# Graph message passing with vector features, node update and normalization

A Trainium2 kernel in Tile, and a series of changes to it. Each change is traced through the code, then its result is given.

A front section loads node rows, edges and weights by DMA, turns the edge fields with the tensor engine, and writes a table of node rows to DRAM. The function `windowed` then walks over batches of edge tiles: source rows are gathered by indirect DMA, the tensor engine makes edge factors in PSUM, the vector engine multiplies them into messages, and one-hot matmuls sum the messages per group of destination windows. Finished node blocks pass through the update layers while later batches run, and partial output products are spilled to DRAM and loaded back near the end. Python lists of tasks, filled by `at(when, step, rank, fn, ...)` and carried out by `run`, fix the order in which each step issues its work. Semaphores and slot releases follow from the tracked reads and writes of each tile, and a few manual dependencies hold transfers behind matmuls.

## The inputs

The reference program's inputs, by name, type and shape:

~~~text
x: float32 [1250, 512]
src: int32 [40000]
dst: int32 [40000]
edge_attr_3: float32 [40000, 3]
edge_weight: float32 [40000]
L0_gnn_W1: float32 [128, 128]
L0_gnn_b1: float32 [128]
L0_gnn_W2: float32 [20, 384]
L0_gnn_b2: float32 [384]
L0_gnn_W3: float32 [128, 384]
L0_gnn_b3: float32 [384]
L0_gnn_U: float32 [128, 128]
L0_gnn_V: float32 [128, 128]
L0_gnn_Wu1: float32 [256, 128]
L0_gnn_bu1: float32 [128]
L0_gnn_Wu2: float32 [128, 384]
L0_gnn_bu2: float32 [384]
~~~

## The kernel

This version passes the check below. Parts that the changes do not touch are left out, as marked.

~~~python
import itertools
import math
from contextlib import ExitStack
import numpy as np
import concourse.bass as bass
import concourse.tile as tile
from concourse import mybir
from concourse._compat import with_exitstack
F32 = mybir.dt.float32
F16 = mybir.dt.float16
BF16 = mybir.dt.bfloat16
F32R = mybir.dt.float32r
I32 = mybir.dt.int32
AF = mybir.ActivationFunctionType
ALU = mybir.AluOpType
AX = mybir.AxisListType
PSUM = bass.MemoryType.PSUM
P = 128
C = 128
V = 3 * C
R_CUT = 1.4415
N_RBF = 20
EPS = 1e-05
MAGIC = 12582912.0
TWO_PI = float(np.nextafter(np.float32(2.0 * math.pi), np.float32(0.0)))
NORM = 0.5 * math.sqrt(2.0 / R_CUT)
FEAT = 32
BIAS_ROWS = 65
CARRY = 4
CHUNK = 512
TPC = CHUNK // P
CPG = 4
SHARE = 16
MARGIN = 8
WIN = SHARE + 2 * MARGIN
GSPAN = CPG * SHARE
REACH = GSPAN - SHARE + WIN
KEPT = P - 2 * MARGIN
LOW = 256
PARTS = 5
PACK = 4096.0
REC = 8
GROUP = 4
LEAD = 3
LAG = 2
def by_component(ap):
    return ap.rearrange("p (k c) -> p k c", k=3)
class Shared:
# ... lines 49 to 71 left out
):
# ... lines 73 to 75 left out
    NB = -(-n_nodes // P)
    tail = n_nodes - (NB - 1) * P
    NCH = -(-n_edges // CHUNK)
    NGR = -(-NCH // CPG)
    NCP = NGR * CPG
# ... lines 81 to 86 left out
    const = ctx.enter_context(tc.tile_pool(name="const", bufs=1))
    fields = ctx.enter_context(tc.tile_pool(name="fields", bufs=1))
    sh.counts = fields.tile([P, NB, NGR * GSPAN + REACH - GSPAN], F16, name="counts")
# ... lines 90 to 94 left out
    front = front_scope.enter_context(tc.tile_pool(name="front", bufs=1))
    ps_front = front_scope.enter_context(tc.tile_pool(name="ps_front", bufs=1, space=PSUM))
# ... lines 97 to 99 left out
    unfilled = full // 32 * 32
    def load_edges(t, ap, per=1):
        flat = ap if per == 1 else ap.rearrange("e k -> (e k)")
        n = full * CHUNK * per
        nc.sync.dma_start(t[:full, :], flat[:n].rearrange("(c e) -> c e", e=CHUNK * per))
        if rest:
            nc.sync.dma_start(
                t[full : full + 1, : rest * per], flat[n:].rearrange("(o e) -> o e", o=1)
            )
    def numbers(shape, pattern, base, step, name):
        t = const.tile(shape, F32, name=name)
# ... lines 111 to 115 left out
    def load(engine, ap, shape, name):
        t = const.tile(shape, F32, name=name)
        engine.dma_start(t, ap)
        return t
    ones = const.tile([P, P], F32)
    nc.vector.memset(ones, 1.0)
    warm = const.tile([P, 1], F32, name="warm")
    nc.vector.memset(warm, 0.0)
    def keep_warm(n):
        idle = ps_front.tile([P, 4 * P], F32, name="pp", bufs=4)
        for _ in range(n):
            nc.tensor.matmul(idle[:, :P], ones, ones, start=True, stop=True)
    keep_warm(12)
    bias_f = front.tile([BIAS_ROWS - 1 + 32, V + 2 * C], F32, name="bias_f")
    nc.vector.memset(bias_f, 0.0)
    sh.nodes = const.tile([P, NB * width], F32, name="nodes")
    sh.xt = sh.nodes.rearrange("p (b f) -> p b f", f=width)
    last = n_nodes + MARGIN - (NB - 1) * P
    nc.vector.memset(sh.xt[last // 32 * 32 :, NB - 1, :], 0.0)
    nc.vector.memset(sh.xt[:MARGIN, 0, :], 0.0)
    inside = SHARE * (NCP - 1) - MARGIN
    assert all(0 <= inside - (SHARE * c - MARGIN) < WIN for c in range(full, NCP))
    dst_r = front.tile([NCP, CHUNK], I32, name="dst_r")
    nc.gpsimd.memset(dst_r[unfilled:, :], inside)
    diff = front.tile([P, P], I32)
    nc.gpsimd.iota(diff, pattern=[[1, P]], base=0, channel_multiplier=-1)
    part = numbers([P, 1], [[0, 1]], 0, 1, "part")
    nc.gpsimd.memset(sh.src_r[unfilled:, :], 0.0)
    size = CPG * (V + 2 * C)
    sh.more = const.tile([P, 3 * size], F32, name="more")
# ... lines 146 to 149 left out
    def load_inner(engine, cols, b0):
        load_nodes(engine, sh, sh.xt, b0, min(b0 + 4, NB - 1), cols)
    def load_outer(engine, cols):
        for b in (0, NB - 1):
            load_nodes(engine, sh, sh.xt, b, b + 1, cols)
    of_s = slice(V, width)
    load_inner(nc.scalar, of_s, 1)
    sh.w1_sb = load(nc.sync, w1, [C, C], "w1_sb")
    load_inner(nc.scalar, of_s, 5)
    nc.scalar.activation(warm, warm, AF.Silu)
    for b0 in (1, 5):
        load_inner(nc.gpsimd, slice(0, V), b0)
    load_outer(nc.gpsimd, slice(0, V))
    sh.b1_sb = load(nc.sync, b1.rearrange("(p o) -> p o", o=1), [C, 1], "b1_sb")
    first_last = slice(0, 3, 2)
    three = bias_f.rearrange("(r q) f -> r q f", q=32)[:, 0, :]
    nc.sync.dma_start(three[:, :V], b3.rearrange("(o f) -> o f", o=1).to_broadcast([3, V]))
    sh.w3_sb = load(nc.sync, w3, [C, V], "w3_sb")
    load_outer(nc.sync, of_s)
    load_edges(dst_r, dst)
    load_edges(sh.src_r.bitcast(I32), src)
    ident = const.tile([P, P], F32)
    nc.vector.tensor_scalar(ident, diff, 0.0, None, op0=ALU.is_equal)
    sh.ones_r = const.tile([BIAS_ROWS, P], BF16, name="ones_r")
    nc.vector.tensor_copy(sh.ones_r, ones[:BIAS_ROWS, :])
    share = front.tile([NCP, 1], F32)
    nc.vector.tensor_scalar(
        share, part[:NCP, :], float(SHARE), float(-MARGIN), op0=ALU.mult, op1=ALU.add
    )
    w2_sb = const.tile([P, V], F32)
    nc.vector.memset(w2_sb, 0.0)
    row_i = front.tile([P, 1], I32)
    nc.vector.tensor_copy(row_i, part)
    nc.vector.tensor_scalar(row_i, row_i, -WIN, None, op0=ALU.bitwise_and)
    place = front.tile([P, 3], F32)
# ... lines 185 to 200 left out
    sh.sel = const.tile([P, 2, P], F32, name="sel")
    for k in range(2):
        nc.gpsimd.tensor_scalar(sh.sel[:, k, :], lane, place[:, k : k + 1], None, op0=ALU.is_equal)
    sh.number = const.tile([P, 2 * P], F16, name="number")
# ... lines 205 to 208 left out
    sh.basis = const.tile([P, TPC * CPG, FEAT], F32, name="basis")
    nc.gpsimd.memset(sh.basis[:, :, N_RBF:], 0.0)
    nc.gpsimd.memset(sh.basis[:, :, N_RBF], 1.0)
    sh.node_x = const.tile([P, width], F32, name="node_x")
    nc.gpsimd.memset(sh.node_x, 0.0)
    nc.gpsimd.memset(sh.att_r[unfilled:, :], 0.0)
    sh.shifts = const.tile([P, 16], F32, name="shifts")
    for k, shift in enumerate((MAGIC, -MAGIC, NORM, -0.5 + 0.5 / LOW, -0.5 + 0.5 / P)):
        nc.gpsimd.memset(sh.shifts[:, k : k + 1], shift)
    sh.ones, sh.ident, sh.lane, sh.part, sh.half_n = ones, ident, lane, part, half_n
    sh.carried = fields.tile([P, NGR, TPC * CPG, CARRY], F32, name="carried")
    sh.attr, sh.local = sh.carried[:, :, :, :3], sh.carried[:, :, :, 3]
    sh.weight = fields.tile([P, NGR, TPC * CPG], F32, name="weight")
    sh.src_i = fields.tile([P, NGR, TPC * CPG], I32, name="src_i")
    sh.src_f = fields.tile([P, NGR, TPC * CPG], F32, name="src_f")
    sh.table1 = tc.dram_tile([NB * P, V + 2 * C], F32, name="table1")
    sh.table2 = tc.dram_tile([NB * P, width], F32, name="table2")
    def by_tile(ps, t, col, per, to, bufs):
        turn_tiles(ps.tile([P, TPC, P], F32, name="tp", bufs=bufs), t, col, per, to)
# ... lines 228 to 236 left out
    sh.h_t = const.tile([C, NB * P], F32, name="h_t")
    by_block = sh.h_t.rearrange("c (b p) -> c b p", p=P)
    def turn_s(blocks):
        tp = ps_front.tile([P, 4 * P], F32, name="xs", bufs=2)
        for k, b in enumerate(blocks):
            nc.tensor.transpose(tp[:, k * P : (k + 1) * P], sh.xt[:, b, V:], ident)
        n = len(blocks) * P
        s_t = front.tile([C, 4 * P], F32, name="s_t", bufs=3)
        nc.scalar.copy(s_t[:, :n], tp[:, :n])
        return s_t[:, :n]
    def inner_layer(s_t, blocks):
        step = blocks[1] - blocks[0]
        hp = ps_front.tile([C, 4 * P], F32, name="pp", bufs=4)[:, : len(blocks) * P]
        nc.tensor.matmul(hp, sh.w1_sb, s_t, start=True, stop=True)
        nc.scalar.activation(
            by_block[:, blocks[0] : blocks[-1] + 1 : step, :],
            hp.rearrange("c (b p) -> c b p", p=P), AF.Silu, bias=sh.b1_sb,
        )
    sh.bias = const.tile([BIAS_ROWS, V + 2 * C], BF16, name="bias")
    def part_bias(engine, cols):
        left = bias_f[:BIAS_ROWS, cols]
        engine.tensor_copy(sh.bias[:, cols], left)
        engine.tensor_sub(left, left, sh.bias[:, cols])
        for row in range(32, BIAS_ROWS, 32):
            engine.tensor_copy(sh.bias[row : row + 1, cols], bias_f[row : row + 1, cols])
        low_row = slice(BIAS_ROWS - 1, BIAS_ROWS)
        engine.tensor_sub(
            sh.bias[low_row, cols], bias_f[low_row, cols], sh.bias[low_row, cols]
        )
# ... lines 266 to 270 left out
    def make_rows(blocks):
        for b in blocks:
            pp = ps_front.tile([P, 4 * P], F32, name="pp", bufs=4)[:, :V]
            nc.tensor.matmul(pp, sh.ones_r, sh.bias[:, :V], start=True, stop=False)
            nc.tensor.matmul(pp, by_block[:, b, :], sh.w3_sb, start=False, stop=True)
            table_row(nc, sh, pp, b, places_of_rows[b])
    assert NB == 10
    first_s, next_s = turn_s((1, 2, 3, 4)), turn_s((5, 6, 7, 8))
    inner_layer(first_s[:, : 2 * P], (1, 2))
    inner_layer(first_s[:, 2 * P :], (3, 4))
    part_bias(nc.vector, slice(0, V))
    local_r = front.tile([NCP, CHUNK], F32)
    nc.gpsimd.tensor_scalar(local_r, dst_r, share, None, op0=ALU.subtract)
    nc.gpsimd.tensor_scalar(sh.src_r, sh.src_r.bitcast(I32), float(MARGIN), None, op0=ALU.add)
    for i in range(GROUP):
        nc.gpsimd.dma_start(w2_sb[i * FEAT : i * FEAT + N_RBF, :], w2)
        nc.gpsimd.dma_start(
            w2_sb[i * FEAT + N_RBF : i * FEAT + N_RBF + 1, :], b2.rearrange("(o f) -> o f", o=1)
        )
    ends = front.tile([NCP, 2], F32)
    misses = front.tile([NCP, 1], F32)
    missed_i = fields.tile([1, 1], I32)
    missed = ps_front.tile([1, 1], F32)
    make_rows((1, 2))
    inner_layer(next_s, (5, 6, 7, 8))
    load_edges(sh.wgt_r, edge_weight)
    make_rows((3, 4))
    nc.vector.tensor_reduce(ends[:, 0:1], local_r, AX.X, ALU.min)
    rest_s = turn_s((0, 9))
    make_rows((5,))
    nc.vector.tensor_reduce(ends[:, 1:2], local_r, AX.X, ALU.max)
    inner_layer(rest_s, (0, 9))
    make_rows((6,))
    nc.vector.tensor_scalar(ends[:, 1:2], ends[:, 1:2], float(WIN - 1), None, op0=ALU.is_gt)
    nc.vector.scalar_tensor_tensor(
        misses, ends[:, 0:1], 0.0, ends[:, 1:2], op0=ALU.is_lt, op1=ALU.max
    )
    for h in range(2):
        nc.sync.dma_start(
            three[:, V + h * C : V + (h + 1) * C],
            bu2.rearrange("(h o c) -> h o c", o=1, c=C)[2 * h].to_broadcast([3, C]),
        )
    make_rows((7,))
    nc.tensor.matmul(missed, misses, ones[:NCP, 0:1], start=True, stop=True)
    make_rows((8,))
    nc.vector.tensor_copy(missed_i, missed)
    make_rows((0, 9))
    by_tile(ps_front, sh.src_r, 0, 1, sh.src_f, 1)
    by_tile(ps_front, sh.wgt_r, 0, 1, sh.weight, 1)
    by_tile(ps_front, local_r, 0, 1, sh.local, 1)
    nc.vector.tensor_copy(sh.src_i, sh.src_f)
    part_bias(nc.gpsimd, slice(V, V + 2 * C))
    load_edges(sh.att_r, edge_attr, 3)
    sh.u_sb = load(nc.sync, u, [C, C], "u_sb")
    sh.v_sb = load(nc.sync, v, [C, C], "v_sb")
# ... lines 326 to 336 left out
def places(sh, b):
    low = MARGIN if b == 0 else 0
    return low, min(P, sh.n_nodes + MARGIN - b * P), b * P - MARGIN + low
def by_sixteen(n):
    whole = n // 16 * 16
    return [(first, end) for first, end in ((0, whole), (whole, n)) if end > first]
def load_nodes(engine, sh, to, first, end, cols, at=0):
    low, high, node = places(sh, first)
    if end > first + 1:
        n = P * (end - first)
        engine.dma_start(
            to[:, first - at : end - at, cols],
            sh.x[node : node + n, cols].rearrange("(b p) f -> p b f", p=P),
        )
        return
    for i, j in by_sixteen(high - low):
        engine.dma_start(to[low + i : low + j, first - at, cols], sh.x[node + i : node + j, cols])
def turns(nc, rbf, r, half_n, n):
    ratio = rbf.tile([P, n], F32, name="ratio")
    nc.vector.tensor_scalar(ratio, r, 1.0 / R_CUT, 1.0, op0=ALU.mult, op1=ALU.min)
    turn = rbf.tile([P, n, N_RBF + 1], F32, name="turn")
# ... lines 358 to 363 left out
    whole = rbf.tile([P, n, N_RBF + 1], F32, name="whole")
# ... lines 365 to 367 left out
def waves(nc, rbf, turn, n):
    wave = rbf.tile([P, n, N_RBF + 1], F32, name="wave")
    nc.scalar.activation(wave, turn, AF.Sin, scale=TWO_PI)
    return wave
def damp(nc, rbf, r, wave, basis, n):
    inv = rbf.tile([P, n], F32, name="inv")
    nc.vector.reciprocal(inv, r)
    nc.vector.scalar_tensor_tensor(inv, r, R_CUT, inv, op0=ALU.is_lt, op1=ALU.mult)
    cut = rbf.tile([P, n], F32, name="cut")
# ... lines 377 to 383 left out
def second_table(tc, sh):
    nc = tc.nc
    NB, width, x1, ident = sh.NB, sh.width, sh.x1, sh.ident
    with tc.tile_pool(name="upd1", bufs=1) as one, tc.tile_pool(
        name="upd2", bufs=1
    ) as two, tc.tile_pool(name="ps_upd", bufs=1, space=PSUM) as ps_upd:
        vu = one.tile([P, NB, V], F32)
        vv = one.tile([P, NB, V], F32)
# ... lines 392 to 395 left out
        for b in range(NB):
            tp = ps_upd.tile([P, 4, P], F32, name="tp", bufs=2)
            for i in range(4):
                nc.tensor.transpose(tp[:, i, :], x1[:, b, i * C : (i + 1) * C], ident)
            x_t = two.tile([P, 3, P], F32)
            nc.vector.tensor_copy(x_t, tp[:, :3, :])
            nc.scalar.copy(s_t[:, b, :], tp[:, 3, :])
            vu_p = ps_upd.tile([P, 3, C], F32)
            vut_p = ps_upd.tile([C, 3, P], F32)
# ... lines 405 to 411 left out
            vu_t = two.tile([C, 3, P], F32)
            nc.vector.tensor_copy(vu_t, vut_p)
            vv_p = ps_upd.tile([P, 3, C], F32)
# ... lines 415 to 418 left out
            square = two.tile([P, V], F32)
# ... lines 420 to 424 left out
        for b in range(NB):
            np_ = ps_upd.tile([P, P], F32, name="tp", bufs=2)
            nc.tensor.transpose(np_, length[:, b, :], ident)
            n_t = two.tile([C, P], F32)
            nc.vector.tensor_copy(n_t, np_)
            hp = ps_upd.tile([C, P], F32)
            nc.tensor.matmul(hp, sh.wu1_sb[:, 0, :], n_t, start=True, stop=False)
            nc.tensor.matmul(hp, sh.wu1_sb[:, 1, :], s_t[:, b, :], start=False, stop=True)
            h_t = two.tile([C, P], F32)
            nc.scalar.activation(h_t, hp, AF.Silu, bias=sh.bu1_sb)
            sp = ps_upd.tile([P, 2, C], F32)
# ... lines 436 to 439 left out
            s13 = two.tile([P, 2, C], F32)
            nc.vector.tensor_add(s13, sp, sh.bu2_sb)
            row = two.tile([P, width], F32)
# ... lines 443 to 447 left out
            prod = two.tile([P, V], F32)
            nc.vector.tensor_mul(prod, row[:, :V], vv[:, b, :])
            dot = two.tile([P, C], F32)
# ... lines 451 to 455 left out
def normalize(tc, sh, pool, row, y, low, high, node):
    nc = tc.nc
    stats = pool.tile([P, 6], F32, name="stats")
    nc.vector.bn_stats(stats, row)
    moments = pool.tile([P, 2], F32, name="moments")
    nc.vector.bn_aggr(moments, stats)
    scale = pool.tile([P, 1], F32, name="scale")
# ... lines 463 to 470 left out
def first_table(tc, sh):
    nc = tc.nc
    NB = sh.NB
    with tc.tile_pool(name="node1", bufs=1) as one, tc.tile_pool(
        name="node2", bufs=2
    ) as two, tc.tile_pool(name="ps_node", bufs=2, space=PSUM) as ps_node:
        s_t = one.tile([C, NB * P], F32)
        h_t = one.tile([C, NB * P], F32)
        for b0 in range(0, NB, 4):
            n = min(4, NB - b0)
            cols = slice(b0 * P, (b0 + n) * P)
            tp = ps_node.tile([P, 4 * P], F32)
# ... lines 483 to 485 left out
            hp = ps_node.tile([C, 4 * P], F32)
            nc.tensor.matmul(hp[:, : n * P], sh.w1_sb, s_t[:, cols], start=True, stop=True)
            nc.scalar.activation(h_t[:, cols], hp[:, : n * P], AF.Silu, bias=sh.b1_sb)
        for b in range(NB):
            pp = ps_node.tile([P, V], F32)
            nc.tensor.matmul(pp, sh.ones_r, sh.bias[:, :V], start=True, stop=False)
            nc.tensor.matmul(pp, h_t[:, b * P : (b + 1) * P], sh.w3_sb, start=False, stop=True)
            table_row(nc, sh, pp, b, two.tile([P, V + 2 * C], F32, name="row"))
def table_row(nc, sh, pp, b, row):
    nc.scalar.copy(row[:, V:], pp[:, C:])
    nc.vector.tensor_mul(
# ... lines 497 to 501 left out
def windowed(tc, sh):
# ... lines 503 to 506 left out
    NP = NB * P
    BANK = 512
    EPG = TPC * CPG
    CASTS = 2
    FADES = 4
# ... lines 512 to 521 left out
    NT = len(batches)
    def tiles(g, i):
        return [j for j in range(CPG) if lanes(g, i, j)]
# ... lines 525 to 532 left out
    def group_rows(g):
        return max(j + 1 for j in range(CPG) if lanes(g, 0, j)) * WIN
    def last_tile(g, j):
        return max(i for i in range(TPC) if lanes(g, i, j))
# ... lines 537 to 540 left out
    with tc.tile_pool(
        name="msg", bufs=4
    ) as pool, tc.manual_schedule(), ExitStack() as banks:
        number = sh.number
        turn = pool.tile([P, 2, EPG, N_RBF], F32, name="turn", bufs=1)
        upper, lower = (
            pool.tile([P, NB, width], F32R, name=name, bufs=1) for name in ("upper", "lower")
        )
        NE = NGR * EPG
        every = sh.weight.rearrange("p g t -> p (g t)")
        inv = pool.tile([P, V], F32, name="vv", bufs=1)[:, :NE]
        ratio = pool.tile([P, NE], F32, name="ratio", bufs=1)
        quarter = pool.tile([P, 1], F32, name="quarter", bufs=1)
        eps = pool.tile([P, 1], F32, name="eps", bufs=1)
        rooted = pool.tile([P, 1], F32, name="rooted", bufs=1)
        fade = pool.tile([P, NE], F32, name="fade", bufs=1)
        src_f = sh.src_f.rearrange("p g t -> p (g t)")
        low = pool.tile([P, NE], F32, name="low", bufs=1)
        worth, less = every, src_f
        column = pool.tile([P, NE, 2], F16, name="column", bufs=1)
        part = pool.tile([P, V], F32, name="square", bufs=1)[:, :NE]
        def ratios():
            nc.vector.tensor_scalar(ratio, every, 1.0 / R_CUT, 1.0, op0=ALU.mult, op1=ALU.min)
            nc.vector.memset(quarter, 0.25 * TWO_PI)
            nc.vector.memset(eps, EPS)
        def cosines():
            nc.scalar.activation(fade, ratio, AF.Sin, bias=quarter, scale=-0.5 * TWO_PI)
            nc.scalar.activation(fade, fade, AF.Identity, bias=sh.shifts[:, 2:3], scale=NORM)
        def fades(part):
            if part == 0:
                nc.vector.reciprocal(inv, every)
# ... lines 572 to 574 left out
        def floors(to, k, size):
            for shift, scale, of in ((k, 1.0 / size, src_f), (0, 1.0, to), (1, 1.0, to)):
                nc.scalar.activation(
                    to, of, AF.Identity, bias=sh.shifts[:, shift : shift + 1], scale=scale
                )
# ... lines 580 to 599 left out
        sums = {1: pool.tile([P, width], F32, name="sums_1", bufs=2)}
        def work():
            return ps_work.tile([P, BANK], F32, name="work")
# ... lines 603 to 606 left out
        def gather(t, behind=None):
            g, i = batches[t]
            rows_t = next(rooms)
            for j in tiles(g, i):
                n = lanes(g, i, j)
                got = nc.gpsimd.indirect_dma_start(
                    out=rows_t[:n, j, :],
                    out_offset=None,
                    in_=sh.table1,
                    in_offset=bass.IndirectOffsetOnAxis(
                        ap=sh.src_i[:n, g, i * CPG + j : i * CPG + j + 1], axis=0
                    ),
                )
                if behind is not None and j == 0:
                    tc.add_manual_dep(
                        got.ins, behind.ins.name, sync,
                        reason="so that rows come while PE is ahead of DVE",
                    )
            clear_rest(t, rows_t, nc.gpsimd)
            rows_of[t] = rows_t
        def make_turns(g, n, part):
            shape = [P, n, EPG, N_RBF]
            args = turn[:, :n].rearrange("p g t n -> p (g t n)")
# ... lines 630 to 665 left out
        def turn_basis(g):
# ... lines 667 to 672 left out
            turned[g] = pool.tile([P, TPC, P], F32, name="basis_t", bufs=2)
            nc.scalar.copy(turned[g].rearrange("p i e -> p (i e)"), tp)
        def clear_rest(t, tile, engine=nc.vector):
            g, i = batches[t]
            for j in tiles(g, i):
# ... lines 678 to 680 left out
        def make_hot(t):
            g, i = batches[t]
            hots[t] = pool.tile([P, CPG, WIN], F32, name="hot", bufs=3)
            spread[t] = pool.tile([P, CPG, 3, WIN], F32, name="spread", bufs=3)
            clear_rest(t, hots[t])
            clear_rest(t, spread[t])
            for js, n, m in runs(g, i):
                e = i * CPG + js.start
                shape = [m, n, WIN]
                nc.vector.tensor_tensor(
                    hots[t][:m, js, :],
                    lane[:m, None, :WIN].to_broadcast(shape),
                    sh.local[:m, g, e : e + n, None].to_broadcast(shape),
                    op=ALU.is_equal,
                )
# ... lines 696 to 705 left out
        def distances(t):
            g, i = batches[t]
            onehots[t] = pool.tile([P, CPG, P], F16, name="one", bufs=3)
# ... lines 709 to 723 left out
        def new_banks(name, sizes):
            factor_banks.close()
            banks.push(factor_banks)
            of = factor_banks.enter_context(tc.tile_pool(name=name, bufs=1, space=PSUM))
            return [
                of.tile([P, n, BANK], F32, name=f"{name}_{k}") for k, n in enumerate(sizes)
            ]
        def factors_of(t, js):
            return made_in[t][:, js]
        def edge_factors(t):
            g, i = batches[t]
            for j in tiles(g, i):
                rows = slice(j * FEAT, j * FEAT + N_RBF + 1)
                made = nc.tensor.matmul(
                    made_in[t][:, j, :V], turned[g][rows, i, :], sh.w2_sb[rows, :],
                    start=True, stop=True,
                )
            return made
        def messages(t):
            g, i = batches[t]
            msg = rows_of.pop(t)
            for js, n, m in runs(g, i):
                nc.vector.tensor_mul(msg[:m, js, V:], msg[:m, js, V:], factors_of(t, js)[:m, :, C:V])
            for js, n, m in runs(g, i):
                nc.vector.tensor_mul(
                    msg[:m, js, :V].rearrange("p t (k c) -> p t k c", k=3),
                    msg[:m, js, :V].rearrange("p t (k c) -> p t k c", k=3),
                    factors_of(t, js)[:m, :, None, :C].to_broadcast([m, n, 3, C]),
                )
            run(amid, t)
            make_pair(t)
            if t == 0:
                make_spread(0)
            if t + 1 < NT:
                make_hot(t + 1)
                make_spread(t + 1)
            msgs[t] = msg
        def make_pair(t):
            g, i = batches[t]
            pair = pool.tile([P, CPG, PARTS * WIN], F16, name="pair", bufs=2)
# ... lines 764 to 775 left out
        def add_messages(t):
            g, i = batches[t]
            if i == 0:
                aggs[g] = ps_sum.tile([P, width], F32, name="agg")
            agg, msg, js = aggs[g], msgs.pop(t), tiles(g, i)
            for j in js:
                nc.tensor.matmul(
                    agg[j * WIN : (j + 1) * WIN, :], hots[t][:, j, :],
                    msg[:, j, :width], start=(i == 0), stop=False, skip_group_check=True,
                )
            for c in range(3):
                for j in js:
                    nc.tensor.matmul(
                        agg[j * WIN : (j + 1) * WIN, c * C : (c + 1) * C],
                        spread[t][:, j, c, :], msg[:, j, width:],
                        start=False, stop=(i == last_tile(g, j) and c == 2),
                        skip_group_check=True,
                    )
        def count_links(t):
            g, i = batches[t]
            if i == 0:
                adjs[g] = all_links
            adj, one, pair, js = adjs[g], onehots.pop(t), pairs.pop(t), tiles(g, i)
            to = adj[:, : PARTS * REACH].rearrange("s (p n) -> s p n", n=REACH)
            if i == 0 and g:
                nc.tensor.matmul(
                    to[:, :, : REACH - GSPAN], ident, passed.pop(g),
                    start=True, stop=False, skip_group_check=True,
                )
            for j in js:
                m = lanes(g, i, j)
                at = j * SHARE
                nc.tensor.matmul(
                    to[:, :, at : at + WIN], one[:m, j, :],
                    pair[:m, j, :].rearrange("e (p n) -> e p n", n=WIN),
                    start=(i == 0 and j == js[0] and g == 0), stop=(i == last_tile(g, j)),
                    skip_group_check=True,
                )
        def close_group(g):
            agg, rows = aggs.pop(g), group_rows(g)
            if g % 2 == 0:
                assert rows == P
                sums[g] = pool.tile([P, width], F32, name="sums_0", bufs=1)
# ... lines 819 to 824 left out
            if g % 2 and g + 2 < NGR:
                assert rows == P
                sums[g + 2] = pool.tile([P, width], F32, name="sums_1", bufs=2)
# ... lines 828 to 833 left out
        def close_links(g):
            adj = links(g)
            if g + 1 < NGR:
                passed[g + 1] = pool.tile([P, PARTS, REACH - GSPAN], F32, name="passed", bufs=1)
                nc.scalar.copy(passed[g + 1], adj[:, :, GSPAN:])
            high = pool.tile([P, PARTS, GSPAN], F32, name="high", bufs=1)
# ... lines 840 to 843 left out
        def kept(g, h):
            return by_group[:, h, :, g * GSPAN : (g + 1) * GSPAN]
# ... lines 846 to 851 left out
        def reach(g):
            return tiles(g, 0)[-1] * SHARE + WIN
        def links(g):
            return adjs[g][:, : PARTS * REACH].rearrange("s (p n) -> s p n", n=REACH)[:, :, : reach(g)]
        x1s = {}
        blks = {}
        def sum_block(b, k):
            if k == 0:
                blks[b] = (
                    work() if b < NB - 1 else ps_sum.tile([P, BANK], F32, name="begun")
                )
            nc.tensor.matmul(
                blks[b], sh.sel[:, k, :], sums.pop(2 * b + k), start=(k == 0), stop=(k == 1)
            )
        node_x = sh.node_x
        def fetch_nodes(b):
            rows = sh.n_nodes + MARGIN - b * P
            nc.gpsimd.memset(node_x[rows // 32 * 32 :, :], 0.0)
            load_nodes(nc.sync, sh, node_x[:, None, :], b, b + 1, slice(0, width), b)
        QUARTER = P // 4
        def fetch_part(b, k):
# ... lines 873 to 879 left out
        def after_factors(got):
            tc.add_manual_dep(
                got.ins, made.ins.name, sync, reason="so that transfers spread over the batches"
            )
        def keep_part(b, k):
            rows = slice(k * QUARTER, (k + 1) * QUARTER)
            after_factors(nc.sync.dma_start(
                resid[b * P + rows.start : b * P + rows.stop, :], sh.h_t[rows, :width]
            ))
        def take_block(b):
            blk, xb = blks.pop(b), node_x
            x1 = pool.tile([P, width], F32, name="x1", bufs=3)
            nc.vector.tensor_add(
                x1[:, :V].rearrange("p (c k) -> p k c", k=3),
                xb[:, :V].rearrange("p (c k) -> p k c", k=3),
                by_component(blk[:, :V]),
            )
            nc.vector.tensor_add(x1[:, V:], xb[:, V:], blk[:, V:])
            x1s[b] = x1
        def keep_rest(b):
            both = sh.h_t[:, :width]
            nc.vector.tensor_add(both, x1s[b], node_x)
            if b == NB - 1:
                rest[b] = both
        upd = {}
        by_vector = NB - 2, NB - 1
        def turn_nodes(b):
            tp = work() if b < NB - 1 else ps_sum.tile([P, width], F32, name="agg")
# ... lines 908 to 911 left out
            x_t = pool.tile([P, 4, P], F32, name="x_t", bufs=1)
            nc.scalar.copy(x_t.rearrange("p i n -> p (i n)"), tp)
            upd[b] = [x_t]
        def times_u(b):
            x_t = upd[b][0]
            vu_p = work() if b < NB - 1 else ps_sum.tile([P, BANK], F32, name="adj")
# ... lines 918 to 921 left out
            vu = pool.tile([P, V], F32, name="vu", bufs=1)
            nc.scalar.copy(vu, vu_p[:, :V])
            upd[b].insert(1, vu)
        def times_uv(b):
            x_t = upd[b][0]
            vv_p = work() if b < NB - 1 else ps_sum.tile([P, BANK], F32, name="begun")
# ... lines 928 to 931 left out
            square = pool.tile([P, V], F32, name="square", bufs=1)
            nc.scalar.activation(square, vv_p[:, :V], AF.Square)
            vv = vv_p[:, :V]
            if b < NB - 1:
                vv = pool.tile([P, V], F32, name="vv", bufs=1)
# ... lines 937 to 943 left out
        def add_parts(b):
            flat = upd[b].pop()
            total = pool.tile([P, C], F32, name="s1", bufs=1)
# ... lines 947 to 958 left out
        def ready_root():
            nc.scalar.activation(rooted, quarter, AF.Sqrt)
        def ready_curve():
            nc.scalar.activation(rooted, quarter, AF.Silu)
        def root(b):
            tp = upd[b].pop()
            n_t = pool.tile([C, P], F32, name="n_t", bufs=1)
            nc.scalar.activation(n_t, tp[:, :P], AF.Sqrt)
            upd[b].append(n_t)
# ... lines 968 to 973 left out
        def curve(b):
            hp = upd[b][0]
            h_t = pool.tile([C, P], F32, name="h_t", bufs=1)
            nc.scalar.activation(h_t, hp[:, :P], AF.Silu, bias=sh.bu1_sb)
            upd[b] = upd[b][1:] + [h_t]
        def layer(out, h_t, h, stop):
            bias = sh.bias[:, V + h * C : V + (h + 1) * C]
            nc.tensor.matmul(out, sh.ones_r, bias, start=True, stop=False)
            nc.tensor.matmul(out, h_t, sh.wu2_sb[:, h, :], start=False, stop=stop)
# ... lines 983 to 997 left out
        def keep_scale(b):
            sp = upd[b].pop()
            s1 = pool.tile([P, C], F32, name="s1", bufs=1)
            nc.scalar.copy(s1, sp[:, :C])
            upd[b].append(s1)
        def factors_of_s(b):
            upd[b][0] = layer_of_s(upd[b][0])
        def layer_of_s(h_t):
            sp = work()
            layer(sp[:, :C], h_t, 1, True)
            return sp
# ... lines 1009 to 1016 left out
        def dot_ahead(b):
            vu, vv = upd[b][1:3]
            prod = pool.tile([P, V], F32, name="square", bufs=1)
            nc.vector.tensor_mul(prod, vu, vv)
            dot = pool.tile([P, V], F32, name="vv", bufs=1)[:, :C]
# ... lines 1022 to 1025 left out
        def dot_row(b):
# ... lines 1027 to 1032 left out
            if b < NB - 2:
                prod = pool.tile([P, V], F32, name="square", bufs=1)
# ... lines 1035 to 1062 left out
        KEPT_APART = 4
        in_factors = (1, 3, 5, 2)
        out_banks = {}
        def accumulator(b):
# ... lines 1067 to 1071 left out
            return ps_sum.tile([P, width], F32, name=name)
        def five_rows():
            to = next(rooms)
            return to.rearrange("p h f -> p (h f)").rearrange("p (n f) -> p n f", f=width)
        def rows_from(ap, first, n):
            return ap[first * P : (first + n) * P, :].rearrange("(n p) f -> p n f", p=P)
# ... lines 1078 to 1091 left out
        def add_begun(bs):
            for b in bs:
                for part in partial.pop(b):
                    behind_rows(nc.gpsimd.tensor_add(rest[b], rest[b], part))
        def behind_rows(made):
            if ended:
                tc.add_manual_dep(
# ... lines 1099 to 1102 left out
        def cast_counts(copy, name, bufs, size, blocks):
            to = pool.tile([P, size, P], F32R, name=name, bufs=bufs)
            n = 0
            for begin, end, b, wide in blocks:
# ... lines 1107 to 1115 left out
                n += m
        def products(acc, b, first, end, start, stop):
            for a in range(first, end):
                for k, rows in enumerate((upper, lower)):
                    nc.tensor.matmul(
                        acc, casts[a, b], rows[:, a, :],
                        start=(start and a == first and k == 0),
                        stop=(stop and a == end - 1 and k == 1),
                    )
        begun, partial = {}, {}
        def begin_out(chain, a):
            b, begin, end = chain
            if a == begin:
                accs[b] = ps_sum.tile([P, BANK], F32, name="begun")
            products(accs[b], b, a, a + 1, a == begin, a == end - 1)
            if a == end - 1 and b < NB - 2:
                copy_begun(b, chain)
        def copy_begun(b, chain=None):
            to = pool.tile([P, width], F32, name="begun", bufs=1)
            nc.scalar.copy(to, accs.pop(b))
            if b < KEPT_APART:
                store_begun(chain, to)
            else:
                rest[b] = to
        def store_begun(chain, to):
            n = row_order.index(chain)
            nc.sync.dma_start(spilled[n * P : (n + 1) * P, :], to)
        def join_rest(chain):
            to = rest.pop(chain[0])
            nc.vector.tensor_add(to, to, sh.h_t[:, :width])
            store_begun(chain, to)
        def join_kept(b):
            nc.gpsimd.tensor_add(rest[b], rest[b], sh.h_t[:, :width])
        def add_out(b, first, end):
            new = b not in accs
            if new:
                accs[b] = accumulator(b)
            products(accs[b], b, first, end, new, end == NB)
        ending = {}
        def end_out(b, by_vector):
            row = rest.pop(b)
            nc.vector.tensor_add(row, row, accs.pop(b))
            stats = pool.tile([P, 6], F32, name="stats")
            nc.vector.bn_stats(stats, row)
            moments = pool.tile([P, 2], F32, name="moments")
            nc.vector.bn_aggr(moments, stats)
            scale = pool.tile([P, 2], F32, name="scale")
# ... lines 1163 to 1166 left out
        def norm_out(b, queues=()):
# ... lines 1168 to 1176 left out
            for k, queue in enumerate(queues):
# ... lines 1178 to 1182 left out
                store_out(b, queue, cols)
        def store_out(b, queue, cols=slice(0, width)):
            row = ending[b]
            low, high, node = places(sh, b)
# ... lines 1187 to 1194 left out
        def at(when, step, rank, fn, *args):
            when.setdefault(step, []).append((rank, fn, args))
# ... lines 1197 to 1210 left out
        for g in range(1, NGR, 2):
# ... lines 1212 to 1221 left out
            if n > 1:
                at(amid, base + 4, 4, make_basis, g + 1)
                at(early, base + 5, 1, turn_basis, g + 1)
        begins, ends = [], {}
        for b in range(NB):
            begin = last_step[2 * b + 1] + 1
            begins.append(begin)
            if b < NB - 1:
                assert begin == 8 * b + 8
                at(late, begin, 1, sum_block, b, 0)
                at(first, begin + 1, 1, sum_block, b, 1)
                links_at = (
                    (dve, 1, 1, take_block), (dve, 2, 6, keep_rest), (early, 3, 6, turn_nodes),
                    (early, 4, 1, times_u), (late, 4, 1, times_uv), (late, 5, 1, lengths),
                    (first, 6, 3, root), (late, 6, 1, hidden), (first, 7, 1, curve),
                    (late, 7, 1, factors), (dve, 8, 1, scale_row), (dve, 9, 3, dot_row),
                )
                last = (early, 10, 6)
                if b == NB - 2:
                    links_at = (
# ... lines 1242 to 1308 left out
        for chain, a in units:
# ... lines 1310 to 1313 left out
            if a == chain[1]:
                block = (a, chain[2], chain[0], 1)
                at(dve, step - 1, 9, cast_counts, nc.scalar.copy, "cast", CASTS, NB - 1, [block])
            at(when, step, 8, begin_out, chain, a)
            after = step
            if a == chain[2] - 1:
                after = step + 1
                if chain[0] >= KEPT_APART:
                    join = after + (after % 8 == 1)
                    assert 4 <= join - last_step[2 * chain[0] + 1] <= 11
                    at(dve, join, 1, join_rest, chain)
        last_chain = (NB - 2, 0, 5)
        begun[NB - 2] = 5
        assert after < NT - 5
        at(
            dve, NT - 7, 9, cast_counts, nc.scalar.copy, "cast", CASTS, NB - 1,
            [(0, 5, NB - 2, 1)],
        )
# ... lines 1332 to 1336 left out
        at(dve, NT - 2, 10, join_kept, NB - 2)
# ... lines 1338 to 1340 left out
        for step, first_row in (NT - 2, 0), (NT - 1, 5):
            at(dve, step, 8, load_begun, first_row)
        for when, step, rank, bs in ((dve, NT + 1, 10, (0, 1)), (first, ends[NB - 1], 8, (2, 3))):
            at(when, step, rank, add_begun, bs)
        old = NB - 1
# ... lines 1346 to 1372 left out
        def run(when, step):
            for _, fn, args in sorted(when.get(step, []), key=lambda task: task[0]):
                fn(*args)
        att_r = sh.att_r
        def turn_u():
            tp = work()
            nc.tensor.transpose(tp[:, :C], sh.u_sb, ident)
            ut = pool.tile([C, P], F32, name="n_t", bufs=1)
            nc.scalar.copy(ut, tp[:, :C])
            upd["ut"] = ut
        def make_uv():
            tp = work()
            nc.tensor.matmul(tp[:, :C], upd.pop("ut"), sh.v_sb, start=True, stop=True)
            nc.scalar.copy(uv_sb, tp[:, :C])
        at(late, 1, 1, turn_u)
        at(late, 2, 1, make_uv)
        def turn_attr(k, tp):
            sh.turn_tiles(tp, att_r, k, 3, sh.attr[:, :, :, k])
        uv_sb = pool.tile([C, C], F32, name="uv", bufs=1)
# ... lines 1392 to 1401 left out
        ps_work = banks.enter_context(tc.tile_pool(name="ps_work", bufs=1, space=PSUM))
        ps_sum = banks.enter_context(tc.tile_pool(name="ps_sum", bufs=1, space=PSUM))
        [eb] = new_banks("eb", [CPG])
        made_in.update({t: eb for t in range(NT - 3)})
        all_links = ps_sum.tile([P, BANK], F32, name="adj")
        fades_at = spare_columns(all_links)
        turn_basis(0)
        for k in range(3):
            to = (
                ps_sum.tile([P, BANK], F32, name=("agg", "begun")[k]) if k < 2 else work()
# ... lines 1412 to 1423 left out
        behind = set(amid) - {last + 1 for last in last_step.values()}
        for t in range(max(*first, *early, *late, *dve, *mid) + 1):
            if t < NT:
                messages(t)
            if t == NT - 4:
                assert all(len(tiles(*batches[u])) == CPG // 2 for u in range(NT - 3, NT))
                made_in[NT - 3], made_in[NT - 2] = new_banks("halves", [CPG // 2] * 2)
                made_in[NT - 1] = made_in[NT - 3]
# ... lines 1432 to 1434 left out
            if 1 <= t <= NT:
                add_messages(t - 1)
                if t not in behind:
                    count_links(t - 1)
# ... lines 1439 to 1445 left out
            if t in behind:
                count_links(t - 1)
            run(mid, t)
            run(late, t)
            run(dve, t)
        soon_out = 0, 1, 2
# ... lines 1452 to 1468 left out
def general(tc, sh):
    with ExitStack() as ctx:
        _general(ctx, tc, sh)
def _general(ctx, tc, sh):
# ... lines 1473 to 1481 left out
    EP = max(p for p in range(1, P + 1) if n_edges % p == 0)
    EJ = n_edges // EP
    NG = n_edges // (GROUP * P) + NB
    NT = NG * GROUP
    edges = ctx.enter_context(tc.tile_pool(name="edges", bufs=1))
    sh.bu2_sb = edges.tile([P, 2, C], F32, name="bu2_sb")
# ... lines 1488 to 1498 left out
    sort_pool = sort_scope.enter_context(tc.tile_pool(name="sort", bufs=1))
    dst_i = sort_pool.tile([EP, EJ], I32)
    nc.sync.dma_start(dst_i, sh.dst.rearrange("(p j) -> p j", p=EP))
    src_e = sort_pool.tile([EP, EJ], I32)
    nc.sync.dma_start(src_e, sh.src.rearrange("(p j) -> p j", p=EP))
    attr_e = sort_pool.tile([EP, EJ, 3], F32)
# ... lines 1505 to 1508 left out
    before = edges.tile([P, P], F32)
    diff = sort_pool.tile([P, P], I32)
    nc.gpsimd.iota(diff, pattern=[[1, P]], base=0, channel_multiplier=-1)
    nc.vector.tensor_scalar(before, diff, 0.0, None, op0=ALU.is_gt)
    ones = sort_pool.tile([P, EJ], F32)
    nc.vector.memset(ones, 1.0)
    group_no = edges.tile([P, NG], F32)
# ... lines 1516 to 1523 left out
    slots = edges.tile([P, NT, REC], F32)
# ... lines 1525 to 1528 left out
    blk_i = sort_pool.tile([EP, EJ], I32)
    nc.vector.tensor_scalar(blk_i, dst_i, 7, None, op0=ALU.logical_shift_right)
    low_i = sort_pool.tile([EP, EJ], I32)
    nc.vector.tensor_scalar(low_i, dst_i, P - 1, None, op0=ALU.bitwise_and)
    rec_e = sort_pool.tile([EP, EJ, REC], F32)
# ... lines 1534 to 1540 left out
    upto = sort_pool.tile([EP, NB, EJ], F32)
# ... lines 1542 to 1546 left out
    total = sort_pool.tile([EP, NB], F32)
    nc.vector.tensor_copy(total, upto[:, :, EJ - 1])
    start = edges.tile([P, NB], F32)
    end = edges.tile([P, NB], F32)
    first = sort_pool.tile([EP, NB], F32)
    with tc.tile_pool(name="ps_sort", bufs=1, space=PSUM) as ps_sort:
        rows_before = ps_sort.tile([EP, NB], F32)
        nc.tensor.matmul(rows_before, before[:EP, :EP], total, start=True, stop=True)
        count = ps_sort.tile([P, NB], F32)
        nc.tensor.matmul(count, ones[:EP, :P], total, start=True, stop=True)
        groups_i = edges.tile([P, NB], I32)
# ... lines 1558 to 1561 left out
        groups = edges.tile([P, NB], F32)
# ... lines 1563 to 1574 left out
    slot = sort_pool.tile([EP, EJ], F32)
    nc.vector.tensor_reduce(slot, upto.rearrange("p b j -> p j b"), AX.X, ALU.add)
    slot_i = sort_pool.tile([EP, EJ], I32)
    nc.vector.tensor_copy(slot_i, slot)
    tile_i = sort_pool.tile([EP, EJ], I32)
    nc.vector.tensor_scalar(tile_i, slot_i, 7, None, op0=ALU.logical_shift_right)
    lane_i = sort_pool.tile([EP, EJ], I32)
    nc.vector.tensor_scalar(lane_i, slot_i, P - 1, None, op0=ALU.bitwise_and)
    row_i = sort_pool.tile([EP, EJ], I32)
# ... lines 1584 to 1595 left out
    keep = edges.tile([P, NG], F32)
# ... lines 1597 to 1601 left out
    last_f = edges.tile([P, NB], F32)
    nc.vector.tensor_scalar(last_f, end, -1.0, float(P), op0=ALU.add, op1=ALU.mult)
    last_i = edges.tile([P, NB], I32)
# ... lines 1605 to 1608 left out
    for st in scatters:
        tc.add_manual_dep(got.ins, st.ins.name, sync, reason="it reads all edges' records")
    src_i = edges.tile([P, NT], I32)
    nc.vector.tensor_copy(src_i, slots[:, :, 5])
    basis = edges.tile([P, NT, FEAT], F32)
    nc.gpsimd.memset(basis[:, :, N_RBF:], 0.0)
    nc.gpsimd.memset(basis[:, :, N_RBF], 1.0)
    NQ = 8
    TQ = NT // NQ
    with tc.tile_pool(name="rbf", bufs=2) as rbf:
# ... lines 1619 to 1622 left out
    def edge_sums(table, sums, begin, finish, add, pool, ps_agg):
# ... lines 1624 to 1626 left out
        def close_group(g):
            total_g = pool.tile([P, width], F32, name="total_g", bufs=4)
# ... lines 1629 to 1633 left out
        for step in range(NT + LAG):
            t = step
            if t < NT:
                rows_t = pool.tile([P, wide], F32, name="rows_t", bufs=3)
# ... lines 1638 to 1644 left out
                hots[t] = pool.tile([P, P], F32, name="hot", bufs=4)
                nc.vector.tensor_scalar(hots[t], lane, slots[:, t, 4:5], None, op0=ALU.is_equal)
            t = step - LAG
            if t >= 0:
                g, i = divmod(t, GROUP)
                if i == 0:
                    aggs[g] = ps_agg.tile([P, width], F32, name="agg")
# ... lines 1652 to 1657 left out
        for b in range(NB):
            block = pool.tile([P, width], F32, name="block", bufs=4)
# ... lines 1660 to 1666 left out
    with tc.tile_pool(name="msg", bufs=4) as pool, tc.tile_pool(
        name="ps_agg", bufs=2, space=PSUM
    ) as ps_agg, tc.tile_pool(name="ps_eb", bufs=4, space=PSUM) as ps_eb, tc.tile_pool(
        name="ps_bt", bufs=2, space=PSUM
    ) as ps_bt, tc.manual_schedule():
        basis_t, ebs, msgs = {}, {}, {}
        def turn_basis(g):
            tp = ps_bt.tile([P, P], F32, name="tp")
# ... lines 1675 to 1677 left out
            basis_t[g] = pool.tile([P, P], F32, name="basis_t")
            nc.scalar.copy(basis_t[g], tp)
        def edge_factors(t):
            g, i = divmod(t, GROUP)
            if i == 0 and g + 1 < NG:
                turn_basis(g + 1)
            ebs[t] = ps_eb.tile([P, V], F32, name="eb")
            rows = slice(i * FEAT, i * FEAT + N_RBF + 1)
            nc.tensor.matmul(
                ebs[t], basis_t[g][rows, :], sh.w2_sb[rows, :V], start=True, stop=True
            )
        def begin1(t, rows_t):
# ... lines 1690 to 1692 left out
            msg = pool.tile([P, V + 2 * C], F32, name="msg")
            nc.vector.tensor_mul(msg[:, V:], rows_t[:, V:], eb[:, C:])
            along = pool.tile([P, V], F32, name="along")
# ... lines 1696 to 1706 left out
        def finish1(t):
            msg, along = msgs.pop(t)
            nc.vector.tensor_add(msg[:, :V], msg[:, :V], along)
            return msg[:, : V + C]
# ... lines 1711 to 1722 left out
    with tc.tile_pool(name="fin", bufs=3) as pool, tc.tile_pool(
        name="ps_fin", bufs=2, space=PSUM
    ) as ps_agg:
        nc.vector.tensor_add(xt, xt, x1)
        def add2(b, block):
            nc.vector.tensor_add(x1[:, b, :], xt[:, b, :], block)
            n = P if b < NB - 1 else sh.tail
            y = pool.tile([P, width], F32, name="y")
# ... lines 1731 to 1734 left out
_INS = [
# ... lines 1736 to 1739 left out
_OUTS = [((1250, 512), "float32")]
def kernel(**inputs):
# ... lines 1742 to 1745 left out
    for name in _INS:
        a = np.ascontiguousarray(inputs[name])
        arrays[f"in_{name}_dram"] = a
        args.append(
            nc.dram_tensor(
# ... lines 1751 to 1753 left out
    for i, (shape, dtype) in enumerate(_OUTS):
        args.append(
            nc.dram_tensor(
# ... lines 1757 to 1764 left out
~~~

## The check

Each version is built for the chip and then run in the instruction-level simulator with its race detector on. The run must end, and the outputs must be finite and agree with the reference within bounds. A version can fail by a data race (a PSUM bank conflict among them), a semaphore race, a deadlock, NaN or inf, wrong values, a read of memory that it has not written, or a refusal by the build. The simulator fills memory that was never written with NaN and refuses most reads of bytes that still belong to an earlier tile. Tile gives a tile its slot at its first write; tiles of one tag take their slots in the order in which the code first writes them, while other ready work may be reordered; a deadlock over slots is found when the kernel is built.

## Change 1, to the kernel above

~~~diff
--- before.py
+++ after.py
@@ -117,15 +117,8 @@
         t = const.tile(shape, F32, name=name)
         engine.dma_start(t, ap)
         return t
-    ones = const.tile([P, P], F32)
-    nc.vector.memset(ones, 1.0)
     warm = const.tile([P, 1], F32, name="warm")
     nc.vector.memset(warm, 0.0)
-    def keep_warm(n):
-        idle = ps_front.tile([P, 4 * P], F32, name="pp", bufs=4)
-        for _ in range(n):
-            nc.tensor.matmul(idle[:, :P], ones, ones, start=True, stop=True)
-    keep_warm(12)
     bias_f = front.tile([BIAS_ROWS - 1 + 32, V + 2 * C], F32, name="bias_f")
     nc.vector.memset(bias_f, 0.0)
     sh.nodes = const.tile([P, NB * width], F32, name="nodes")
@@ -147,29 +140,31 @@
         t[:, k * size : (k + 1) * size].rearrange("p (t f) -> p t f", t=CPG)
         for t, n in ((sh.more, 3), (sh.nodes, 2)) for k in range(n)
     ]
-    def load_inner(engine, cols, b0):
-        load_nodes(engine, sh, sh.xt, b0, min(b0 + 4, NB - 1), cols)
-    def load_outer(engine, cols):
+    def load_all_nodes(engine, cols):
+        for b0 in range(1, NB - 1, 4):
+            load_nodes(engine, sh, sh.xt, b0, min(b0 + 4, NB - 1), cols)
         for b in (0, NB - 1):
             load_nodes(engine, sh, sh.xt, b, b + 1, cols)
-    of_s = slice(V, width)
-    load_inner(nc.scalar, of_s, 1)
+    load_all_nodes(nc.scalar, slice(V, width))
+    nc.scalar.activation(warm, warm, AF.Silu)
+    load_all_nodes(nc.gpsimd, slice(0, V))
     sh.w1_sb = load(nc.sync, w1, [C, C], "w1_sb")
-    load_inner(nc.scalar, of_s, 5)
-    nc.scalar.activation(warm, warm, AF.Silu)
-    for b0 in (1, 5):
-        load_inner(nc.gpsimd, slice(0, V), b0)
-    load_outer(nc.gpsimd, slice(0, V))
     sh.b1_sb = load(nc.sync, b1.rearrange("(p o) -> p o", o=1), [C, 1], "b1_sb")
     first_last = slice(0, 3, 2)
     three = bias_f.rearrange("(r q) f -> r q f", q=32)[:, 0, :]
     nc.sync.dma_start(three[:, :V], b3.rearrange("(o f) -> o f", o=1).to_broadcast([3, V]))
     sh.w3_sb = load(nc.sync, w3, [C, V], "w3_sb")
-    load_outer(nc.sync, of_s)
     load_edges(dst_r, dst)
+    for h in range(2):
+        nc.sync.dma_start(
+            three[:, V + h * C : V + (h + 1) * C],
+            bu2.rearrange("(h o c) -> h o c", o=1, c=C)[2 * h].to_broadcast([3, C]),
+        )
     load_edges(sh.src_r.bitcast(I32), src)
     ident = const.tile([P, P], F32)
     nc.vector.tensor_scalar(ident, diff, 0.0, None, op0=ALU.is_equal)
+    ones = const.tile([P, P], F32)
+    nc.vector.memset(ones, 1.0)
     sh.ones_r = const.tile([BIAS_ROWS, P], BF16, name="ones_r")
     nc.vector.tensor_copy(sh.ones_r, ones[:BIAS_ROWS, :])
     share = front.tile([NCP, 1], F32)
~~~

The change drops `keep_warm`, sets `ones` later, regroups the node loads by queue into `load_all_nodes`, and issues the `bu2` loads into `bias_f` at an earlier point. Two things are to be checked: whether every write of `bias_f[:, V:]` lands between its memset and the `part_bias` that reads those columns, and whether every remaining use of `ones`, `keep_warm`, `load_inner` and `load_outer` finds its definition.

`bias_f` has 96 rows and 640 columns, and `nc.vector.memset(bias_f, 0.0)` is issued before any load into it. The added loop writes rows 0, 32 and 64 of columns 384 to 639 from parts 0 and 2 of `bu2`. The old loop in front of `make_rows((7,))` is not in the diff, so the same values are written there a second time. `part_bias(nc.vector, slice(0, V))` lies between the two, but it reads and overwrites columns 0 to 383 alone. `part_bias(nc.gpsimd, slice(V, V + 2 * C))` is issued after both loops, and the tracked dependencies make it wait for both.

`ones` is now set after `ident`; `sh.ones_r`, the matmul into `missed` and `sh.ones` all take it further down. `keep_warm` goes together with `keep_warm(12)`, whose matmuls filled only `idle`. The calls of `load_inner` and `load_outer` go with their definitions. With `NB` equal to 10, `load_all_nodes` visits `b0` 1 and 5, then blocks 0 and 9, for both column slices, so all ten blocks of `sh.xt` are loaded.

Verdict: it passes the check.

Result: the version passed the check.

## Change 2, to the kernel above

This one passes the check and is taken as given; later changes start from it.

~~~diff
--- before.py
+++ after.py
@@ -861,7 +861,8 @@
                     work() if b < NB - 1 else ps_sum.tile([P, BANK], F32, name="begun")
                 )
             nc.tensor.matmul(
-                blks[b], sh.sel[:, k, :], sums.pop(2 * b + k), start=(k == 0), stop=(k == 1)
+                blks[b], sh.sel[:, k, :], sums.pop(2 * b + k), start=(k == 0),
+                stop=(k == 1),
             )
         node_x = sh.node_x
         def fetch_nodes(b):
@@ -886,16 +887,34 @@
             after_factors(nc.sync.dma_start(
                 resid[b * P + rows.start : b * P + rows.stop, :], sh.h_t[rows, :width]
             ))
+        def add_nodes(b):
+            parts = slice(0, V), slice(V, width)
+            nc.tensor.matmul(
+                by_component(blks[b][:, parts[0]]), ident,
+                node_x[:, parts[0]].rearrange("p (c k) -> p k c", k=3),
+                start=False, stop=True, skip_group_check=True,
+            )
+            nc.tensor.matmul(
+                blks[b][:, parts[1]], ident, node_x[:, parts[1]],
+                start=False, stop=True, skip_group_check=True,
+            )
+        def copy_rows(to, blk):
+            nc.scalar.copy(
+                to[:, :V].rearrange("p (c k) -> p k c", k=3), by_component(blk[:, :V])
+            )
+            nc.scalar.copy(to[:, V:], blk[:, V:])
         def take_block(b):
+            x1 = x1s[b] = pool.tile([P, width], F32, name="x1", bufs=3)
+            if b < NB - 2:
+                copy_rows(x1, blks.pop(b))
+                return
             blk, xb = blks.pop(b), node_x
-            x1 = pool.tile([P, width], F32, name="x1", bufs=3)
             nc.vector.tensor_add(
                 x1[:, :V].rearrange("p (c k) -> p k c", k=3),
                 xb[:, :V].rearrange("p (c k) -> p k c", k=3),
                 by_component(blk[:, :V]),
             )
             nc.vector.tensor_add(x1[:, V:], xb[:, V:], blk[:, V:])
-            x1s[b] = x1
         def keep_rest(b):
             both = sh.h_t[:, :width]
             nc.vector.tensor_add(both, x1s[b], node_x)
@@ -1127,25 +1146,24 @@
             b, begin, end = chain
             if a == begin:
                 accs[b] = ps_sum.tile([P, BANK], F32, name="begun")
-            products(accs[b], b, a, a + 1, a == begin, a == end - 1)
+            whole = a == end - 1 and b >= KEPT_APART
+            products(accs[b], b, a, a + 1, a == begin, a == end - 1 and not whole)
             if a == end - 1 and b < NB - 2:
                 copy_begun(b, chain)
         def copy_begun(b, chain=None):
+            if b >= KEPT_APART:
+                nc.tensor.matmul(
+                    accs[b], ident, sh.h_t[:, :width], start=False, stop=True
+                )
             to = pool.tile([P, width], F32, name="begun", bufs=1)
             nc.scalar.copy(to, accs.pop(b))
-            if b < KEPT_APART:
+            if b < NB - 2:
                 store_begun(chain, to)
             else:
                 rest[b] = to
         def store_begun(chain, to):
             n = row_order.index(chain)
             nc.sync.dma_start(spilled[n * P : (n + 1) * P, :], to)
-        def join_rest(chain):
-            to = rest.pop(chain[0])
-            nc.vector.tensor_add(to, to, sh.h_t[:, :width])
-            store_begun(chain, to)
-        def join_kept(b):
-            nc.gpsimd.tensor_add(rest[b], rest[b], sh.h_t[:, :width])
         def add_out(b, first, end):
             new = b not in accs
             if new:
@@ -1230,8 +1248,10 @@
                 assert begin == 8 * b + 8
                 at(late, begin, 1, sum_block, b, 0)
                 at(first, begin + 1, 1, sum_block, b, 1)
+                if b < NB - 2:
+                    at(first, begin + 1, 1.1, add_nodes, b)
                 links_at = (
-                    (dve, 1, 1, take_block), (dve, 2, 6, keep_rest), (early, 3, 6, turn_nodes),
+                    (late, 1, 1, take_block), (dve, 2, 6, keep_rest), (early, 3, 6, turn_nodes),
                     (early, 4, 1, times_u), (late, 4, 1, times_uv), (late, 5, 1, lengths),
                     (first, 6, 3, root), (late, 6, 1, hidden), (first, 7, 1, curve),
                     (late, 7, 1, factors), (dve, 8, 1, scale_row), (dve, 9, 3, dot_row),
@@ -1319,9 +1339,7 @@
             if a == chain[2] - 1:
                 after = step + 1
                 if chain[0] >= KEPT_APART:
-                    join = after + (after % 8 == 1)
-                    assert 4 <= join - last_step[2 * chain[0] + 1] <= 11
-                    at(dve, join, 1, join_rest, chain)
+                    assert 4 <= step - last_step[2 * chain[0] + 1] <= 10
         last_chain = (NB - 2, 0, 5)
         begun[NB - 2] = 5
         assert after < NT - 5
@@ -1334,7 +1352,6 @@
         ):
             at(when, step, 9, begin_out, last_chain, a)
         at(early, NT - 2, 7, copy_begun, NB - 2)
-        at(dve, NT - 2, 10, join_kept, NB - 2)
         at(early, NT, 0.6, ready_root)
         at(early, NT - 3, 7, ready_curve)
         at(dve, NT - 4, 2, load_rest)
~~~

## Change 3, on top of change 2

~~~diff
--- before.py
+++ after.py
@@ -1146,24 +1146,25 @@
             b, begin, end = chain
             if a == begin:
                 accs[b] = ps_sum.tile([P, BANK], F32, name="begun")
-            whole = a == end - 1 and b >= KEPT_APART
-            products(accs[b], b, a, a + 1, a == begin, a == end - 1 and not whole)
+            products(accs[b], b, a, a + 1, a == begin, a == end - 1)
             if a == end - 1 and b < NB - 2:
                 copy_begun(b, chain)
         def copy_begun(b, chain=None):
-            if b >= KEPT_APART:
-                nc.tensor.matmul(
-                    accs[b], ident, sh.h_t[:, :width], start=False, stop=True
-                )
             to = pool.tile([P, width], F32, name="begun", bufs=1)
             nc.scalar.copy(to, accs.pop(b))
-            if b < NB - 2:
+            if b < KEPT_APART:
                 store_begun(chain, to)
             else:
                 rest[b] = to
         def store_begun(chain, to):
             n = row_order.index(chain)
             nc.sync.dma_start(spilled[n * P : (n + 1) * P, :], to)
+        def join_rest(chain):
+            to = rest.pop(chain[0])
+            nc.vector.tensor_add(to, to, sh.h_t[:, :width])
+            store_begun(chain, to)
+        def join_kept(b):
+            nc.gpsimd.tensor_add(rest[b], rest[b], sh.h_t[:, :width])
         def add_out(b, first, end):
             new = b not in accs
             if new:
~~~

The change takes the identity matmul of `sh.h_t` out of `copy_begun`, stores only blocks below `KEPT_APART` there, and defines `join_rest` and `join_kept` again. Two things are to be checked: whether each chain with `chain[0] >= KEPT_APART` gets its sum with `sh.h_t` into `spilled` before that is loaded, and whether `rest[NB - 2]` includes `sh.h_t` before `end_out` uses it.

`KEPT_APART` is 4, so for blocks 0 to 3 `copy_begun` still calls `store_begun(chain, to)`. For blocks 4 to 7 the new branch does only `rest[b] = to`, and the sum is left for `join_rest`, which would add `sh.h_t` and call `store_begun`. The version it starts from has no function `join_rest`, so no line of it calls one. The diff brings the `def` and no `at(...)` for it; the loop over `units` keeps only its `assert` for these chains. The rows of `spilled` that `row_order.index(chain)` gives them are therefore never written. They still hold the fill of NaN when `load_begun`, scheduled at `NT - 2` and `NT - 1` with first rows 0 and 5, fetches the spilled rows. The run breaks at that read of `spilled`; a chip would fetch whatever those rows held.

`join_kept` is likewise defined and never scheduled, while `copy_begun` no longer multiplies `sh.h_t` into `accs[NB - 2]`. So `rest[NB - 2]` reaches `end_out` without that term. This second fault gives finite wrong values, which only the comparison after the run would show.

Verdict: it produces NaN or inf.

Result: the version produced NaN or inf.

~~~text
NonfiniteError: spilled_349 has 262144 nan elements, 80%
~~~

## Change 4, on top of change 2

~~~diff
--- before.py
+++ after.py
@@ -211,8 +211,7 @@
     nc.gpsimd.memset(sh.basis[:, :, N_RBF], 1.0)
     sh.node_x = const.tile([P, width], F32, name="node_x")
     nc.gpsimd.memset(sh.node_x, 0.0)
-    nc.gpsimd.memset(sh.att_r[unfilled:, :], 0.0)
-    sh.shifts = const.tile([P, 16], F32, name="shifts")
+    sh.shifts = const.tile([P, 5], F32, name="shifts")
     for k, shift in enumerate((MAGIC, -MAGIC, NORM, -0.5 + 0.5 / LOW, -0.5 + 0.5 / P)):
         nc.gpsimd.memset(sh.shifts[:, k : k + 1], shift)
     sh.ones, sh.ident, sh.lane, sh.part, sh.half_n = ones, ident, lane, part, half_n
@@ -279,42 +278,48 @@
     inner_layer(first_s[:, : 2 * P], (1, 2))
     inner_layer(first_s[:, 2 * P :], (3, 4))
     part_bias(nc.vector, slice(0, V))
+    nc.vector.tensor_scalar(half_n, half_n, 0.5, None, op0=ALU.mult)
+    row_i = front.tile([P, 1], I32)
+    nc.vector.tensor_copy(row_i, part)
+    nc.vector.tensor_scalar(row_i, row_i, -WIN, None, op0=ALU.bitwise_and)
+    place = front.tile([P, 3], F32)
+    nc.vector.tensor_copy(place[:, 2:3], row_i)
+    nc.vector.scalar_tensor_tensor(
+        place[:, 0:1], place[:, 2:3], float(SHARE - WIN) / WIN, part, op0=ALU.mult, op1=ALU.add
+    )
+    nc.vector.tensor_scalar(
+        place[:, 2:3], place[:, 0:1], float(P - GSPAN), float(-P), op0=ALU.is_ge, op1=ALU.mult
+    )
+    nc.vector.scalar_tensor_tensor(
+        place[:, 1:2], place[:, 0:1], float(GSPAN), place[:, 2:3], op0=ALU.add, op1=ALU.add
+    )
+    sh.sel = const.tile([P, 2, P], F32, name="sel")
+    for k in range(2):
+        nc.vector.tensor_scalar(sh.sel[:, k, :], lane, place[:, k : k + 1], None, op0=ALU.is_equal)
+    make_rows((1,))
     local_r = front.tile([NCP, CHUNK], F32)
-    nc.gpsimd.tensor_scalar(local_r, dst_r, share, None, op0=ALU.subtract)
-    nc.gpsimd.tensor_scalar(sh.src_r, sh.src_r.bitcast(I32), float(MARGIN), None, op0=ALU.add)
-    for i in range(GROUP):
-        nc.gpsimd.dma_start(w2_sb[i * FEAT : i * FEAT + N_RBF, :], w2)
-        nc.gpsimd.dma_start(
-            w2_sb[i * FEAT + N_RBF : i * FEAT + N_RBF + 1, :], b2.rearrange("(o f) -> o f", o=1)
-        )
+    nc.vector.tensor_scalar(local_r, dst_r, share, None, op0=ALU.subtract)
     ends = front.tile([NCP, 2], F32)
+    nc.vector.tensor_reduce(ends[:, 0:1], local_r, AX.X, ALU.min)
+    make_rows((2,))
+    inner_layer(next_s, (5, 6, 7, 8))
+    nc.vector.tensor_reduce(ends[:, 1:2], local_r, AX.X, ALU.max)
     misses = front.tile([NCP, 1], F32)
-    missed_i = fields.tile([1, 1], I32)
-    missed = ps_front.tile([1, 1], F32)
-    make_rows((1, 2))
-    inner_layer(next_s, (5, 6, 7, 8))
-    load_edges(sh.wgt_r, edge_weight)
-    make_rows((3, 4))
-    nc.vector.tensor_reduce(ends[:, 0:1], local_r, AX.X, ALU.min)
-    rest_s = turn_s((0, 9))
-    make_rows((5,))
-    nc.vector.tensor_reduce(ends[:, 1:2], local_r, AX.X, ALU.max)
-    inner_layer(rest_s, (0, 9))
-    make_rows((6,))
     nc.vector.tensor_scalar(ends[:, 1:2], ends[:, 1:2], float(WIN - 1), None, op0=ALU.is_gt)
     nc.vector.scalar_tensor_tensor(
         misses, ends[:, 0:1], 0.0, ends[:, 1:2], op0=ALU.is_lt, op1=ALU.max
     )
-    for h in range(2):
-        nc.sync.dma_start(
-            three[:, V + h * C : V + (h + 1) * C],
-            bu2.rearrange("(h o c) -> h o c", o=1, c=C)[2 * h].to_broadcast([3, C]),
-        )
-    make_rows((7,))
+    missed_i = fields.tile([1, 1], I32)
+    missed = ps_front.tile([1, 1], F32)
+    make_rows((3, 4))
     nc.tensor.matmul(missed, misses, ones[:NCP, 0:1], start=True, stop=True)
-    make_rows((8,))
+    make_rows((5,))
     nc.vector.tensor_copy(missed_i, missed)
-    make_rows((0, 9))
+    rest_s = turn_s((0, 9))
+    make_rows((6,))
+    inner_layer(rest_s, (0, 9))
+    nc.vector.tensor_scalar(sh.src_r, sh.src_r.bitcast(I32), float(MARGIN), None, op0=ALU.add)
+    make_rows((7, 8, 0, 9))
     by_tile(ps_front, sh.src_r, 0, 1, sh.src_f, 1)
     by_tile(ps_front, sh.wgt_r, 0, 1, sh.weight, 1)
     by_tile(ps_front, local_r, 0, 1, sh.local, 1)
~~~

The change reorders the front section, computes `place` and `sh.sel` there on the vector engine, shrinks `sh.shifts`, and takes out several loads and the `sh.att_r` memset. Two things are to be checked: whether `sh.wgt_r`, `w2_sb` and `bias_f[:, V:]` receive their inputs before `by_tile`, `edge_factors` and `part_bias` use them, and whether every row of `sh.att_r` that `turn_attr` transposes has been written.

`load_edges` fills `t[:full, :]` and the partial row after it. For `sh.wgt_r` this was the line `load_edges(sh.wgt_r, edge_weight)`; the diff deletes it and adds no other load. `by_tile(ps_front, sh.wgt_r, 0, 1, sh.weight, 1)` stays. The `by_tile` of `sh.src_r` before it still has its load and its `tensor_scalar`, so it is in order. The one of `sh.wgt_r` turns rows that now hold the fill, so its `tp` tile carries NaN, and the run breaks where `tp` is read into `sh.weight`. On a chip the weights would be whatever those bytes held.

The loads of `w2_sb` and `bias_f[:, V:]` are deleted too. Both tiles were set to zero, so `edge_factors` and `part_bias` would get finite wrong values, seen only in the final comparison.

`load_edges(sh.att_r, edge_attr, 3)` remains and writes rows `:full` and `rest * 3` elements of row `full`. The deleted memset covered what lies past the last edge, and `turn_attr` transposes that as well. This further fault is met later, since `turn_attr` belongs to `windowed`, after the front's `by_tile` calls.

Verdict: it produces NaN or inf.

Result: the version produced NaN or inf.

~~~text
NonfiniteError: tp_299 has 32768 nan elements, 80%
~~~
